# Attention row sums: second-half key sums moved from the Vector engine to accumulating DMAs, with a twelve-slot, half-major exponential ring

A Trainium2 kernel in raw Bass, reviewed for correctness before it was run.

## The reference

~~~python
import numpy as np
import jax
import jax.numpy as jnp
def _softmax(x, axis=-1):
    return jax.nn.softmax(x, axis=axis)
def _gelu(x):
    return jax.nn.gelu(x, approximate=True)
def _silu(x):
    return jax.nn.silu(x)
def _sigmoid(x):
    return jax.nn.sigmoid(x)
def _layernorm(x, axis=-1, eps=1e-5):
    m = jnp.mean(x, axis=axis, keepdims=True)
    v = jnp.var(x, axis=axis, keepdims=True)
    return (x - m) / jnp.sqrt(v + eps)
def _scatter_add(tgt, idx, src, axis=0):
    return tgt.at[idx].add(src)
def _segment_sum(src, seg, n):
    return jax.ops.segment_sum(src, seg, n)
kernel_name = 'mk_conv_seq_d1_conv_nchw64_aabca4'
def setup_inputs(seed: int = 0):
    np.random.seed(seed)
    _w = jnp.asarray
    def _rec_inputs():
        import jax
        import jax.numpy as jnp
        _gk = jax.random.key(seed)
        x = -0.0009438 + 1 * jax.random.normal(jax.random.fold_in(_gk, 1), (2, 64, 96, 96), jnp.float32)
        return x
    x = _rec_inputs()
    def _L0_conv_setup():
        import jax, jax.numpy as jnp
        import numpy as np
        from jax import lax
        EPS = 1e-05
        def group_norm1(x, g, b):
            mu = jnp.mean(x, axis=(1, 2, 3), keepdims=True)
            var = jnp.var(x, axis=(1, 2, 3), keepdims=True)
            xn = (x - mu) * lax.rsqrt(var + EPS)
            return xn * g[None, :, None, None] + b[None, :, None, None]
        def dwconv(x, w, b):
            C = x.shape[1]
            k = w.shape[-1]
            p = k // 2
            out = lax.conv_general_dilated(x, w, (1, 1), [(p, p), (p, p)], dimension_numbers=('NCHW', 'OIHW', 'NCHW'), feature_group_count=C)
            return out + b[None, :, None, None]
        def conv1x1(x, w, b):
            return jnp.einsum('oc,bchw->bohw', w, x) + b[None, :, None, None]
        key = jax.random.key(seed)
        ks = jax.random.split(key, 10)
        B, C, H, W = (2, 64, 96, 96)
        s = 0.05
        return {'x': jax.random.normal(ks[0], (B, C, H, W), jnp.float32), 'n1_g': jnp.ones((C,), jnp.float32), 'n1_b': jnp.zeros((C,), jnp.float32), 'w3': jax.random.normal(ks[1], (C, 1, 3, 3), jnp.float32) * s, 'b3': jnp.zeros((C,), jnp.float32), 'w5': jax.random.normal(ks[2], (C, 1, 5, 5), jnp.float32) * s, 'b5': jnp.zeros((C,), jnp.float32), 'w7': jax.random.normal(ks[3], (C, 1, 7, 7), jnp.float32) * s, 'b7': jnp.zeros((C,), jnp.float32), 'gate_w': jax.random.normal(ks[4], (C, C), jnp.float32) * s, 'gate_b': jnp.zeros((C,), jnp.float32), 'proj_w': jax.random.normal(ks[5], (C, C), jnp.float32) * s, 'proj_b': jnp.zeros((C,), jnp.float32), 'n2_g': jnp.ones((C,), jnp.float32), 'n2_b': jnp.zeros((C,), jnp.float32), 'q_w': jax.random.normal(ks[6], (C, C), jnp.float32) * s, 'q_b': jnp.zeros((C,), jnp.float32), 'k_w': jax.random.normal(ks[7], (C, C), jnp.float32) * s, 'k_b': jnp.zeros((C,), jnp.float32), 'v_w': jax.random.normal(ks[8], (C, C), jnp.float32) * s, 'v_b': jnp.zeros((C,), jnp.float32)}
    _L0_conv_all = _L0_conv_setup()
    _L0_conv_in = {k: v for k, v in _L0_conv_all.items() if k in ('n1_g', 'n1_b', 'w3', 'b3', 'w5', 'b5', 'w7', 'b7', 'gate_w', 'gate_b', 'proj_w', 'proj_b', 'n2_g', 'n2_b', 'q_w', 'q_b', 'k_w', 'k_b', 'v_w', 'v_b', )}
    del _L0_conv_all
    return {
        "x": x,
        "L0_conv_n1_g": _L0_conv_in["n1_g"],
        "L0_conv_n1_b": _L0_conv_in["n1_b"],
        "L0_conv_w3": _L0_conv_in["w3"],
        "L0_conv_b3": _L0_conv_in["b3"],
        "L0_conv_w5": _L0_conv_in["w5"],
        "L0_conv_b5": _L0_conv_in["b5"],
        "L0_conv_w7": _L0_conv_in["w7"],
        "L0_conv_b7": _L0_conv_in["b7"],
        "L0_conv_gate_w": _L0_conv_in["gate_w"],
        "L0_conv_gate_b": _L0_conv_in["gate_b"],
        "L0_conv_proj_w": _L0_conv_in["proj_w"],
        "L0_conv_proj_b": _L0_conv_in["proj_b"],
        "L0_conv_n2_g": _L0_conv_in["n2_g"],
        "L0_conv_n2_b": _L0_conv_in["n2_b"],
        "L0_conv_q_w": _L0_conv_in["q_w"],
        "L0_conv_q_b": _L0_conv_in["q_b"],
        "L0_conv_k_w": _L0_conv_in["k_w"],
        "L0_conv_k_b": _L0_conv_in["k_b"],
        "L0_conv_v_w": _L0_conv_in["v_w"],
        "L0_conv_v_b": _L0_conv_in["v_b"],
    }
def reference(x, L0_conv_n1_g, L0_conv_n1_b, L0_conv_w3, L0_conv_b3, L0_conv_w5, L0_conv_b5, L0_conv_w7, L0_conv_b7, L0_conv_gate_w, L0_conv_gate_b, L0_conv_proj_w, L0_conv_proj_b, L0_conv_n2_g, L0_conv_n2_b, L0_conv_q_w, L0_conv_q_b, L0_conv_k_w, L0_conv_k_b, L0_conv_v_w, L0_conv_v_b):
    import jax
    import jax.numpy as jnp
    def _L0_conv_ref(x, n1_g, n1_b, w3, b3, w5, b5, w7, b7, gate_w, gate_b, proj_w, proj_b, n2_g, n2_b, q_w, q_b, k_w, k_b, v_w, v_b):
        import jax, jax.numpy as jnp
        import numpy as np
        from jax import lax
        EPS = 1e-05
        def group_norm1(x, g, b):
            mu = jnp.mean(x, axis=(1, 2, 3), keepdims=True)
            var = jnp.var(x, axis=(1, 2, 3), keepdims=True)
            xn = (x - mu) * lax.rsqrt(var + EPS)
            return xn * g[None, :, None, None] + b[None, :, None, None]
        def dwconv(x, w, b):
            C = x.shape[1]
            k = w.shape[-1]
            p = k // 2
            out = lax.conv_general_dilated(x, w, (1, 1), [(p, p), (p, p)], dimension_numbers=('NCHW', 'OIHW', 'NCHW'), feature_group_count=C)
            return out + b[None, :, None, None]
        def conv1x1(x, w, b):
            return jnp.einsum('oc,bchw->bohw', w, x) + b[None, :, None, None]
        B, C, H, W = x.shape
        h = group_norm1(x, n1_g, n1_b)
        f = dwconv(h, w3, b3) + dwconv(h, w5, b5) + dwconv(h, w7, b7)
        g = jax.nn.sigmoid(conv1x1(f, gate_w, gate_b))
        x = x + conv1x1(f * g, proj_w, proj_b)
        h = group_norm1(x, n2_g, n2_b)
        N = H * W
        q = conv1x1(h, q_w, q_b).reshape(B, C, N).transpose(0, 2, 1)
        k = conv1x1(h, k_w, k_b).reshape(B, C, N)
        v = conv1x1(h, v_w, v_b).reshape(B, C, N).transpose(0, 2, 1)
        scale = C ** (-0.5)
        attn = jax.nn.softmax(jnp.einsum('bnc,bcm->bnm', q, k) * scale, axis=-1)
        out = jnp.einsum('bnm,bmc->bnc', attn, v)
        out = out.transpose(0, 2, 1).reshape(B, C, H, W)
        return x + out
    def _gn(v, G=32, eps=1e-5):
        B_, C_, H_, W_ = v.shape
        g = v.reshape(B_, G, C_ // G, H_, W_)
        m = jnp.mean(g, axis=(2, 3, 4), keepdims=True)
        s = jnp.var(g, axis=(2, 3, 4), keepdims=True)
        return ((g - m) / jnp.sqrt(s + eps)).reshape(v.shape)
    def _ln_c(v, eps=1e-6):
        m = jnp.mean(v, axis=1, keepdims=True)
        s = jnp.var(v, axis=1, keepdims=True)
        return (v - m) / jnp.sqrt(s + eps)
    def _ln_t(v, eps=1e-5):
        m = jnp.mean(v, axis=-1, keepdims=True)
        s = jnp.var(v, axis=-1, keepdims=True)
        return (v - m) / jnp.sqrt(s + eps)
    def _to_tokens(v):
        B_, C_, H_, W_ = v.shape
        return v.reshape(B_, C_, H_ * W_).transpose(0, 2, 1)
    def _from_tokens(t, like):
        B_, C_, H_, W_ = like.shape
        return t.transpose(0, 2, 1).reshape(B_, C_, H_, W_)
    x = _L0_conv_ref(x, L0_conv_n1_g, L0_conv_n1_b, L0_conv_w3, L0_conv_b3, L0_conv_w5, L0_conv_b5, L0_conv_w7, L0_conv_b7, L0_conv_gate_w, L0_conv_gate_b, L0_conv_proj_w, L0_conv_proj_b, L0_conv_n2_g, L0_conv_n2_b, L0_conv_q_w, L0_conv_q_b, L0_conv_k_w, L0_conv_k_b, L0_conv_v_w, L0_conv_v_b)
    return x
_drawn_inputs = setup_inputs
def setup_inputs(seed=0):
    import zlib
    import numpy as np
    out = dict(_drawn_inputs(seed))
    spreads = {'L0_conv_n1_g': (1.0, 0.6),
     'L0_conv_n1_b': (0.0, 0.8),
     'L0_conv_b3': (0.0, 0.365),
     'L0_conv_b5': (0.0, 0.359),
     'L0_conv_b7': (0.0, 0.417),
     'L0_conv_gate_b': (0.0, 0.8),
     'L0_conv_proj_b': (0.0, 0.1),
     'L0_conv_n2_g': (1.0, 0.6),
     'L0_conv_n2_b': (0.0, 0.1),
     'L0_conv_q_b': (0.0, 0.8),
     'L0_conv_k_b': (0.0, 0.8),
     'L0_conv_v_b': (0.0, 0.1)}
    factors = {'L0_conv_gate_w': 6.101, 'L0_conv_q_w': 5.974, 'L0_conv_k_w': 5.855}
    for name, (base, spread) in spreads.items():
        noise = np.random.default_rng([zlib.crc32(name.encode()), seed]).standard_normal(out[name].shape)
        drawn = base * np.exp(spread * noise) if base else spread * noise
        out[name] = jnp.asarray(drawn.astype(out[name].dtype))
    for name, factor in factors.items():
        out[name] = (out[name] * factor).astype(out[name].dtype)
    return out
~~~

## The kernel before

This version passed the check below.

Parts that the change does not touch are left out, as marked.

~~~python
from contextlib import ExitStack
import numpy as np
import concourse.bass as bass
from concourse import mybir
F32 = mybir.dt.float32
F16 = mybir.dt.float16
ALU = mybir.AluOpType
ACT = mybir.ActivationFunctionType
AX = mybir.AxisListType
RMAX = bass.bass_isa.ReduceOp.max
B, C, H, W = 2, 64, 96, 96
P = 128
N = H * W
HR = H // 2
NHALF = HR * W
EPS = 1e-5
CH = 512
HCH = CH // 2
NCH = NHALF // CH
NBLK = N // CH
NPAIR = N // (2 * P)
NQT = CH // P
NVIS = NQT * NCH
GP = 4
NG = NPAIR // GP
NSLOT = 8
H_ACT, H_DVE = 2, 3
KW = 7
PAD = KW // 2
WINDOWS, GRP = 4, 32
WROWS = H // WINDOWS
WIN = WROWS + 2 * PAD
BIAS_ROW = WIN
XW = W + 2 * PAD
GROUPS, COLS = 4, 4
NK = C // GROUPS
NSET = NK // COLS
WN = WINDOWS * W
TAP_COLS = NK * KW
BAND_ROWS = 4
BAND_GROUPS = WROWS // BAND_ROWS
K_ROWS = KW + 1
AHEAD = 4
ROW_SUMS = 6
RECS = 8
SEEDED = (0, 1)
QK_TOP = 2.0 ** 14
ROUNDING = 1.0 + 2.0 ** -10
ONE = 2.0 ** 14
M_ROW = 1.0 / (ONE * 64)
def program(nc, x, x_rows, conv_w, per_row, per_channel, matrices, matrices_t, out):
    with ExitStack() as ctx:
        def sb(name, shape, dt=F32):
            return ctx.enter_context(nc.sbuf_tensor(name, shape, dt))
        def sem(name):
            return ctx.enter_context(nc.semaphore(name))
        def flat(t):
            return t.rearrange("p a b -> p (a b)")
        f_dram = nc.dram_tensor("f_scratch", (B, C, N), F32, kind="Internal").ap()
# ... lines 60 to 68 left out
        wT = sb("wT", [P, 5, P])
        WG, WP, WV, WQ, WK = range(5)
        wstat = sb("wstat", [P, 6])
        wmax = sb("wmax", [P, 6])
        xs = sb("xs", [P, NHALF])
        f = sb("f", [P, NHALF])
        vals = sb("vals", [P, NHALF])
        N_XR, N_BANDS = B * NK * WINDOWS * XW, TAP_COLS * WROWS
        N_E, N_Q = NSLOT * 2 * CH, NHALF
        arena = sb("arena", [P, N_E + 2 * N_Q + NHALF])
        xr = arena[:, 0:N_XR].rearrange("p (b k w x) -> p b k w x", b=B, k=NK, w=WINDOWS)
        bands = arena[:, N_XR:N_XR + N_BANDS].rearrange("p (m r) -> p m r", r=WROWS)
        E = arena[:, 0:N_E].rearrange("p (s t c) -> p s t c", s=NSLOT, t=2)
        QQ = arena[:, N_E:N_E + N_Q].bitcast(F16).rearrange("p (h n) -> p h n", h=2)
        KK = arena[:, N_E + N_Q:N_E + 2 * N_Q].bitcast(F16).rearrange("p (h n) -> p h n", h=2)
        x1 = arena[:, N_E + 2 * N_Q:N_E + 2 * N_Q + NHALF]
        arena2 = sb("arena2", [P, 2 * GROUPS * WN])
        evac = arena2[:].rearrange("p (s g n) -> p s g n", s=2, g=GROUPS)
        N_QS = 2 * 3 * CH // 2
        QS = arena2[:, 0:N_QS].bitcast(F16).rearrange("p (s k c) -> p s k c", s=2, k=3)
        accA = arena2[:, N_QS:N_QS + 2 * CH].rearrange("p (s c) -> p s c", s=2)
        accB = arena2[:, N_QS + 2 * CH:N_QS + 3 * CH]
        N_SHIFT, N_W = WROWS * GRP, GROUPS * TAP_COLS
        shifts = f[:, 0:N_SHIFT].rearrange("p (r i) -> p r i", r=WROWS)
        wsum = f[:, N_SHIFT:N_SHIFT + N_W]
# ... lines 94 to 103 left out
        spread = sb("spread", [P, 2])
        reach = sb("reach", [P, 2])
        mean_abs = sb("mean_abs", [P, 1])
        grec = sb("grec", [P, 1])
        bnd = sb("bnd", [P, 10])
        one16 = sb("one16", [P, P], F16)
        QM = sb("QM", [P, 2, CH], F16)
        mseed = sb("mseed", [P, 2, CH])
        mxp = sb("mxp", [P, NQT, NCH])
        m4 = sb("m4", [P, NQT])
        negm = sb("negm", [P, NQT, P], F16)
        accS = sb("accS", [P, CH])
        pva = sb("pva", [P, HCH])
        pvb = sb("pvb", [P, HCH])
        pvt = sb("pvt", [P, HCH])
        rsum = sb("rsum", [P, HCH])
        rec = sb("rec", [P, HCH])
        xst = sb("xst", [P, 2, HCH])
        ot = sb("ot", [P, 2, HCH])
        V = vals[:].rearrange("p (t h c) -> p t h c", h=2, c=C)
        T = E[:, 0:2, :, :].rearrange("p a b c -> p (a b) c")
        gs = E[:, 2:4, :, :].rearrange("p a b c -> p (a b) c")
        QH, QL, KH, KL = QQ[:, 0, :], QQ[:, 1, :], KK[:, 0, :], KK[:, 1, :]
        ps = ctx.enter_context(nc.psum_tensor("ps", [P, 8, CH], F32))
        S_BANK, MX_BANK, ACC_BANK, SUM_BANK = 0, 4, 6, 7
        GS_PAIRS = 4
        STAT_BANK = 3
        STAT1_BANK = (7, 3)
        PROJ_BANK = 2
        prm_in = sem("prm_in")
        mat_in = sem("mat_in")
        x_ready = sem("x_ready")
        xr_in = [[sem(f"xr_in{b}{q}") for q in range(NSET)] for b in range(B)]
        cw_in = sem("cw_in")
# ... lines 138 to 184 left out
        mx_free = sem("mx_free")
        nm_ready = sem("nm_ready")
        mb_ready = sem("mb_ready")
        m_ready = sem("m_ready")
        mseed_ready = sem("mseed_ready")
        seeded = sem("seeded")
        s_ready = sem("s_ready")
        e_ready = sem("e_ready")
        pv_free = sem("pv_free")
        adda_free = sem("adda_free")
        addb_free = sem("addb_free")
        accb_out = sem("accb_out")
        sum_ready = sem("sum_ready")
        rs_ready = sem("rs_ready")
        rs_copied = sem("rs_copied")
        rec_ready = sem("rec_ready")
        pv_summed = sem("pv_summed")
        acc_free = sem("acc_free")
        xst_ready = [sem("xst_ready0"), sem("xst_ready1")]
        o_ready = sem("o_ready")
        o_stored = [sem("o_stored0"), sem("o_stored1")]
        QK_CHUNKS = [(0, 0)] + [(1, c) for c in range(NCH)] + [(0, c) for c in range(1, NCH)]
        ITEMS = QK_CHUNKS + [(2, g) for g in range(NCH)]
        LOOK = 3
        LATE = 2
        ITEM_BANK = (2, 3, 6)
        FIRST_MX = (0, 4)
# ... lines 212 to 214 left out
        BESIDE = 2 * NSET - 2
        def conv_bank(s):
            return 4 if s >= BESIDE else 4 * (s % 2)
        def blk(b, j):
            return NBLK * b + j
        def slot_of(par, p):
            return (NPAIR * par + p) % NSLOT
        def is_seeded(b, p):
            return b in SEEDED and p % 2 == 1 and p >= 3
        SEEDS = sum(is_seeded(SEEDED[0], p) for p in range(NPAIR))
        def seeds_before(b, j, p):
            return SEEDS * (NBLK * SEEDED.index(b) + j) + sum(is_seeded(b, q) for q in range(p))
        def pair0(b, j):
            return NPAIR * blk(b, j)
        block = ctx.enter_context(nc.Block())
        @block.sync
        def _(sp):
            def load_x(b):
                for h in (0, 1):
                    sp.dma_start(xs[C * h:C * h + C, :], x[b, :, h * NHALF:(h + 1) * NHALF]).then_inc(x_ready, 16)
            def load_rows(b):
                for q in range(NSET):
                    at = slice(COLS * q, COLS * q + COLS)
                    sp.dma_start(xr[:, b, at, :, :], x_rows[b, :, at, :, :]).then_inc(xr_in[b][q], 16)
            def put_convolved(b, q):
                s = NSET * b + q
                sp.wait_ge(conv_out, s + 1)
# ... lines 242 to 258 left out
            for h in (0, 1):
                at = slice(C * h, C * h + C)
                sp.dma_start(wT[at, :, at], matrices_t[:, :, :]).then_inc(mat_in, 16)
                sp.dma_start(wnat[at, :, at], matrices[:, :, :]).then_inc(nat_in, 16)
            load_x(0)
            sp.wait_ge(bands_ps, BAND_GROUPS)
# ... lines 265 to 272 left out
            for q in range(NSET - 1):
                put_convolved(1, q)
            def stage_queries(at, half):
                for part, of in ((0, QH), (1, QL)):
                    for h in (0, 1):
                        sp.dma_start(QS[C * h:C * h + C, half, part, :], of[C * half:C * half + C, bass.ds(at, CH)]
                                     ).then_inc(qs_in[half], 16)
            def stage_max_queries(at, half):
                for h in (0, 1):
                    sp.dma_start(QM[C * h:C * h + C, half, :], QH[C * half:C * half + C, bass.ds(at, CH)]
                                 ).then_inc(qm_in[half], 16)
            def first_queries(b):
# ... lines 285 to 290 left out
                stage_queries(0, 0)
            def pixels(at, half, h):
                return bass.ds(at + half * NHALF + h * HCH, HCH)
            def attend(b, i, par, store, queries=True, max_queries=True):
# ... lines 295 to 310 left out
                if store:
                    store_out(b, i - 1, before, par)
            def store_out(b, i, at, par):
                sp.wait_ge(o_ready, blk(b, 2 * i + par) + 2)
                for h in (0, 1):
                    sp.dma_start(out[b, :, pixels(at, par, h)], ot[C * h:C * h + C, par, :]
# ... lines 317 to 338 left out
            for par in (0, 1):
                sp.wait_ge(o_stored[par], 32 * (B * NBLK // 2 + 1))
        @block.gpsimd
        def _(pool):
            band = shifts[0:K_ROWS, :, :]
            nc.gpsimd.memset(band, 0.0).then_inc(pool_step, 1)
            nc.gpsimd.memset(ident[:], 0.0).then_inc(pool_step, 1)
            nc.gpsimd.memset(ones[:], 1.0).then_inc(const_ready, 1)
            nc.gpsimd.memset(flat(wT[:]), 0.0).then_inc(const_ready, 1)
            nc.gpsimd.memset(flat(wnat), 0.0).then_inc(const_ready, 1)
            pool.wait_ge(pool_step, 2)
            nc.gpsimd.affine_select(out=band, in_=band, compare_op=ALU.not_equal, fill=1.0, base=0,
                                    pattern=[[-1, WROWS], [1, GRP]], channel_multiplier=-1).then_inc(pool_step, 1)
            pool.wait_ge(pool_step, 3)
            nc.gpsimd.affine_select(out=band, in_=band, compare_op=ALU.is_ge, fill=0.0, base=KW - 1,
                                    pattern=[[0, WROWS], [0, GRP]], channel_multiplier=-1).then_inc(pool_step, 1)
            pool.wait_ge(pool_step, 4)
            last = shifts[0:K_ROWS, :, BIAS_ROW]
            nc.gpsimd.affine_select(out=last, in_=last, compare_op=ALU.not_equal, fill=1.0, base=-KW,
                                    pattern=[[0, WROWS]], channel_multiplier=1).then_inc(shifts_ready, 1)
            pool.wait_ge(shifts_ready, 1)
            nc.gpsimd.affine_select(out=ident[:], in_=ident[:], compare_op=ALU.not_equal, fill=1.0, base=0,
                                    pattern=[[-1, P]], channel_multiplier=1).then_inc(const_ready, 1)
            nc.gpsimd.memset(one16[:], ONE).then_inc(const_ready, 1)
            nc.gpsimd.sem_inc(adda_free, NSLOT)
            pool.wait_ge(wstat_ready, 1)
            nc.gpsimd.partition_all_reduce(wmax[:], wstat[:], P, RMAX).then_inc(wmax_ready, 1)
            pool.wait_ge(core_ready, 1)
            for k in range(NSET):
                for e, w in enumerate((0, WINDOWS - 1)):
                    pool.wait_ge(rows_scaled, NK + COLS * (k + 1))
                    at = xr[:, 1, COLS * k:COLS * k + COLS, w, PAD:PAD + W]
                    nc.gpsimd.tensor_tensor(at, at, edges[:, e:e + 1].unsqueeze(2).to_broadcast([P, COLS, W]), ALU.mult
                                            ).then_inc(xr_ready, 1)
            def add_a(n, p):
                e = E[:, slot_of(n % 2, p), 0, :]
                pool.wait_ge(e_ready, NPAIR * n + p + 2)
                pool.wait_ge(adda_free, NSLOT + NPAIR * n + p)
                nc.gpsimd.tensor_tensor(accA[:, n % 2, :], accA[:, n % 2, :], e, ALU.add).then_inc(adda_free, 1)
            def first_a(n):
                pool.wait_ge(e_ready, NPAIR * n + 3)
                nc.gpsimd.tensor_tensor(accA[:, n % 2, :], E[:, slot_of(n % 2, 0), 0, :], E[:, slot_of(n % 2, 1), 0, :],
                                        ALU.add).then_inc(adda_free, 2)
            def total(n):
                pool.wait_ge(adda_free, NSLOT + NPAIR * (n + 1))
                pool.wait_ge(accb_out, n + 1)
                if n:
                    pool.wait_ge(rs_ready, n)
                nc.gpsimd.tensor_tensor(accS[:], accA[:, n % 2, :], accB[:], ALU.add).then_inc(sum_ready, 1)
            def fill_source(n):
                pool.wait_ge(m_ready, n + 1)
                nc.gpsimd.tensor_scalar(mseed[:, n % 2, :], QS[:, n % 2, 2, :], ONE * C, None, ALU.mult).then_inc(mseed_ready, 1)
            def attend(b, j):
                n = blk(b, j)
                fill_source(n)
                first_a(n)
                if j:
                    total(n - 1)
                for p in range(2, NPAIR):
                    add_a(n, p)
                    if j and p == 12:
                        pool.wait_ge(acc_free, 4 * n)
                        if n > 1:
                            pool.wait_ge(o_ready, n)
                        nc.gpsimd.tensor_tensor(pvt[:], pva[:], pvb[:], ALU.add).then_inc(pv_summed, 1)
                    if j and p == 28:
                        pool.wait_ge(rec_ready, RECS * n)
                        pool.wait_ge(pv_summed, n)
                        nc.gpsimd.tensor_tensor(pvt[:], pvt[:], rec[:], ALU.mult).then_inc(norm_done, 1)
            for b in range(B):
                for c in range(NCH):
                    pool.wait_ge(sig_ready, NCH * b + c + 1)
                    at = f[:, c * CH:(c + 1) * CH]
                    nc.gpsimd.tensor_tensor(at, at, gs[:, c % 3, :], ALU.mult).then_inc(fg_ready, 1)
                pool.wait_ge(spread_ready, b + 1)
                nc.gpsimd.partition_all_reduce(reach[:], spread[:], P, RMAX).then_inc(reach_ready, 1)
                for c, (which, chunk) in enumerate(QK_CHUNKS):
                    n = 2 * NCH * b + c
                    cols = slice(chunk * CH, (chunk + 1) * CH)
                    hi, lo = ((QH, QL), (KH, KL))[which]
                    pool.wait_ge(t_ready, n + 1)
                    pool.wait_ge(hi_ready, n + 1)
                    nc.gpsimd.tensor_tensor(lo[:, cols], T[:, c % 4, :], hi[:, cols], ALU.subtract).then_inc(lo_ready, 1)
                for j in range(NBLK):
                    attend(b, j)
# ... lines 424 to 426 left out
                else:
                    pool.wait_ge(acc_free, 4 * (n + 1))
                    pool.wait_ge(o_ready, n + 1)
                    nc.gpsimd.tensor_tensor(pvt[:], pva[:], pvb[:], ALU.add).then_inc(pv_summed, 1)
        @block.scalar
        def _(act):
            act.sem_inc(e_ready, 1)
            def exponentials(n, p):
                m = NPAIR * n + p
                buf = p % 2
                act.wait_ge(s_ready, m + 1)
                act.wait_ge(pv_free, m + 1)
                act.wait_ge(adda_free, m + 1)
                act.wait_ge(addb_free, m + 1)
                nc.scalar.activation(flat(E[:, slot_of(n % 2, p), :, :]),
                                     flat(ps[:, S_BANK + 2 * buf:S_BANK + 2 * buf + 2, :]),
                                     ACT.Exp, scale=bnd[:, 6:7]).then_inc(e_ready, 1)
            def move_pv(n, parts=((0, 0), (0, 1), (1, 0), (1, 1))):
                act.wait_ge(pv_free, NSLOT + NPAIR * (n + 1))
                if n:
                    act.wait_ge(pv_summed, n)
                for k, h in parts:
                    nc.scalar.activation((pva, pvb)[k][C * h:C * h + C, :],
                                         ps[C * k:C * k + C, ACC_BANK, h * HCH:(h + 1) * HCH], ACT.Copy).then_inc(acc_free, 1)
            def copy_row_sums(n, bank):
                act.wait_ge(rs_ready, n + 1)
                if n:
                    act.wait_ge(rec_ready, RECS * n)
                nc.scalar.activation(rsum[:], ps[:, bank, 0:HCH], ACT.Copy).then_inc(rs_copied, 1)
            def widen_maxima(n):
# ... lines 457 to 461 left out
            def place_maxima(n):
                act.wait_ge(mb_ready, n + 1)
                nc.scalar.activation(QS[:, n % 2, 2, :], ps[:, S_BANK, :], ACT.Copy).then_inc(m_ready, 1)
            def seed(b, j, p):
                n = blk(b, j)
                act.wait_ge(mseed_ready, n + 1)
                act.wait_ge(e_ready, NPAIR * n + p)
                nc.scalar.activation(ps[:, S_BANK + 2:S_BANK + 4, :], mseed[:, n % 2, :].unsqueeze(1).to_broadcast([P, 2, CH]), ACT.Copy
                                     ).then_inc(seeded, 1)
# ... lines 471 to 496 left out
                                     ps[:, i, 0:BAND_ROWS * TAP_COLS].rearrange("p (r m) -> p r m", r=BAND_ROWS), ACT.Copy
                                     ).then_inc(bands_out, 1)
            for i in range(BAND_GROUPS):
                take_bands(i)
            for b in range(B):
                root(b)
                act.wait_ge(aff_ready, b + 1)
                for k in range(NK):
                    scale_rows(b, k)
            for b in range(B):
                if b:
                    act.wait_ge(adda_free, NSLOT + pair0(b, 0) - GS_PAIRS)
                    act.wait_ge(addb_free, NSLOT + pair0(b, 0) - GS_PAIRS)
                for c in range(NCH):
                    n = NCH * b + c
                    act.wait_ge(gate_ready, n + 1)
                    if c >= 3:
                        act.wait_ge(fg_ready, n - 2)
                    nc.scalar.activation(gs[:, c % 3, :], ps[:, c % 2, :], ACT.Sigmoid,
                                         bias=prm[:, GB:GB + 1]).then_inc(sig_ready, 1)
                    if b and c in (1, 2):
                        move_pv(blk(b, 0) - 1, ((c - 1, 0), (c - 1, 1)))
                    if b and c == 3:
                        copy_row_sums(blk(b, 0) - 1, MX_BANK + 1)
                if b == 0:
# ... lines 522 to 551 left out
                    attend(b, j)
                if b + 1 == B:
                    move_pv(blk(b, NBLK - 1))
        @block.vector
        def _(dve):
            steps = [0]
            def chain(ins):
                steps[0] += 1
                ins.then_inc(dve_step, 1)
                dve.wait_ge(dve_step, steps[0])
            dve.sem_inc(o_ready, 1)
            dve.sem_inc(mx_free, 1)
            dve.sem_inc(addb_free, NSLOT)
            def row_masks():
                chain(nc.vector.tensor_reduce(fold[:], ident[:].rearrange("p (g i) -> p i g", g=GROUPS), AX.X, ALU.add))
                nc.vector.tensor_reduce(edges[:, 0:1], fold[:, 0:PAD], AX.X, ALU.add)
                nc.vector.tensor_reduce(edges[:, 1:2], fold[:, WROWS + PAD:WIN], AX.X, ALU.add)
                chain(nc.vector.tensor_reduce(edges[:, 2:3], fold[:, PAD:PAD + WROWS], AX.X, ALU.add))
                chain(nc.vector.tensor_scalar(edges[:, 0:2], edges[:, 0:2], -1.0, 1.0, ALU.mult, ALU.add))
                nc.vector.tensor_scalar(core[:], ones[:], edges[:, 2:3], None, ALU.mult).then_inc(core_ready, 1)
            def joint_kernel():
                dve.wait_ge(cw_in, 16)
                r = slice(0, K_ROWS)
                chain(nc.vector.tensor_tensor(wsum[r, :], wraw[r, 0, :], wraw[r, 1, :], ALU.add))
                nc.vector.tensor_tensor(wsum[r, :], wsum[r, :], wraw[r, 2, :], ALU.add).then_inc(wsum_ready, 1)
            def weight_norms():
                dve.wait_ge(nat_in, 32)
# ... lines 579 to 587 left out
            def moments(n, share, gamma=None):
# ... lines 589 to 596 left out
                chain(nc.vector.scalar_tensor_tensor(out=tot[:, 1:2], in0=ps[:, bank, 2:3], scalar=share,
                                                     in1=tot[:, 1:2], op0=ALU.mult, op1=ALU.add))
                nc.vector.tensor_scalar(var[:, 0:1], tot[:, 1:2], EPS, None, ALU.add).then_inc(var_ready, 1)
                dve.wait_ge(root_ready, n + 1)
                chain(nc.vector.reciprocal(tot[:, 1:2], var[:, 1:2]))
# ... lines 602 to 609 left out
            def norm(n, gamma, beta):
                moments(n, 1.0 / P, gamma)
                nc.vector.scalar_tensor_tensor(out=aff[:, 1:2], in0=aff[:, 0:1], scalar=tot[:, 0:1], in1=prm[:, beta:beta + 1],
                                               op0=ALU.mult, op1=ALU.add).then_inc(aff_ready, 1)
            def row_stats(b):
                for k in range(NK):
# ... lines 616 to 618 left out
                dve.wait_ge(bn1_done, NK * (b + 1))
                nc.vector.bn_aggr(mv[:], flat(bn1[:])).then_inc(st_in, 1)
            def row_norm(b):
                dve.wait_ge(rowp_in, 16)
                moments(b, 1.0 / H)
                chain(nc.vector.tensor_scalar(aff1[:, b, 0, :], rowp[:, 0, :], tot[:, 1:2], None, ALU.mult))
                nc.vector.scalar_tensor_tensor(out=aff1[:, b, 1, :], in0=aff1[:, b, 0, :], scalar=tot[:, 0:1],
                                               in1=rowp[:, 1, :], op0=ALU.mult, op1=ALU.add).then_inc(aff_ready, 1)
            def mask_rows(k):
                dve.wait_ge(rows_scaled, COLS * (k + 1))
                for e, w in enumerate((0, WINDOWS - 1)):
                    at = xr[:, 0, COLS * k:COLS * k + COLS, w, PAD:PAD + W]
                    nc.vector.tensor_scalar(at, at, edges[:, e:e + 1], None, ALU.mult).then_inc(xr_ready, 1)
            def take_convolved(s):
                dve.wait_ge(conv_ps, s + 1)
                if s >= 2:
                    dve.wait_ge(f_out[s % 2], 16 * COLS * (s // 2))
                nc.vector.tensor_copy(evac[:, s % 2, :, :], ps[:, conv_bank(s):conv_bank(s) + 4, 0:WN]).then_inc(conv_out, 1)
            def reduce_max(m, v, bank=MX_BANK):
                if v == 0 and m:
                    dve.wait_ge(m4_done, m // NVIS)
                dve.wait_ge(mx_ready, m + 1)
                nc.vector.reduce_max(flat(mxp[:])[:, v:v + 1], flat(ps[:, bank:bank + 2, :]), AX.X).then_inc(mx_free, 1)
            def maxima(n):
                dve.wait_ge(mx_free, 1 + NVIS * (n + 1))
                if n:
                    dve.wait_ge(nm_ready, n)
                nc.vector.reduce_max(m4[:], mxp[:], AX.X).then_inc(m4_done, 1)
            def add_b(n, p):
                e = E[:, slot_of(n % 2, p), 1, :]
                dve.wait_ge(e_ready, NPAIR * n + p + 2)
                if p == 1:
                    nc.vector.tensor_tensor(ps[:, SUM_BANK, :], E[:, slot_of(n % 2, 0), 1, :], e, ALU.add).then_inc(addb_free, 2)
                else:
                    dve.wait_ge(addb_free, NSLOT + NPAIR * n + p)
                    nc.vector.tensor_tensor(ps[:, SUM_BANK, :], ps[:, SUM_BANK, :], e, ALU.add).then_inc(addb_free, 1)
            def sums_out(n):
                dve.wait_ge(addb_free, NSLOT + NPAIR * (n + 1))
                if n:
                    dve.wait_ge(sum_ready, n)
                nc.vector.tensor_copy(accB[:], ps[:, SUM_BANK, :]).then_inc(accb_out, 1)
                dve.wait_ge(accb_out, n + 1)
            def reciprocals(n, k):
                dve.wait_ge(rs_copied, n + 1)
                if n:
                    dve.wait_ge(norm_done, n)
                at = slice(k * HCH // RECS, (k + 1) * HCH // RECS)
                nc.vector.reciprocal(rec[:, at], rsum[:, at]).then_inc(rec_ready, 1)
            def move_last_pv(n):
                dve.wait_ge(pv_free, NSLOT + NPAIR * (n + 1))
                if n:
                    dve.wait_ge(pv_summed, n)
                nc.vector.tensor_copy(pvb[C:P, :], ps[C:P, ACC_BANK, HCH:CH]).then_inc(acc_free, 1)
            def sum_pv(n):
                dve.wait_ge(acc_free, 4 * (n + 1))
                dve.wait_ge(o_ready, n + 1)
                nc.vector.tensor_tensor(pvt[:], pva[:], pvb[:], ALU.add).then_inc(pv_summed, 1)
            def normalize(n):
                dve.wait_ge(rec_ready, RECS * (n + 1))
                dve.wait_ge(pv_summed, n + 1)
                nc.vector.tensor_tensor(pvt[:], pvt[:], rec[:], ALU.mult).then_inc(norm_done, 1)
            def write_out(b, j):
# ... lines 681 to 685 left out
                nc.vector.scalar_tensor_tensor(out=ot[:, j % 2, :], in0=pvt[:], scalar=prm[:, VB:VB + 1],
                                               in1=xst[:, j % 2, :], op0=ALU.add, op1=ALU.add).then_inc(o_ready, 1)
            def attend(b, j):
                n = blk(b, j)
                if j:
                    move_last_pv(n - 1)
                for p in range(NPAIR):
                    if p < NPAIR - AHEAD:
                        if j + 1 < NBLK:
                            if j:
                                reduce_max(NVIS * (n + 1) + AHEAD + p, AHEAD + p)
                            else:
                                v = p + p // 8
                                reduce_max(NVIS * (n + 1) + v, v)
                    elif j + 2 < NBLK:
                        v = p - (NPAIR - AHEAD)
                        reduce_max(NVIS * (n + 2) + v, v)
                    if p + 1 < NPAIR:
                        add_b(n, p + 1)
                    if j == 0 and p < NPAIR - AHEAD and p % 8 == 7:
                        reduce_max(NVIS * (n + 1) + p + p // 8 + 1, p + p // 8 + 1)
                    if p == NPAIR - AHEAD - 1 and j + 1 < NBLK:
                        maxima(n + 1)
                    if j:
                        if 11 <= p < 11 + 2 * RECS and p % 2:
                            reciprocals(n - 1, (p - 11) // 2)
                        if p == 32:
                            write_out(b, j - 1)
                sums_out(n)
            joint_kernel()
            dve.wait_ge(const_ready, 4)
            row_masks()
            row_stats(0)
            row_norm(0)
            for k in range(NSET):
                mask_rows(k)
            row_stats(1)
            take_convolved(0)
            row_norm(1)
            nc.vector.tensor_copy(ident16[:], ident[:]).then_inc(const_ready, 1)
            weight_norms()
            for s in range(1, BESIDE):
                take_convolved(s)
            for b in range(B):
                def x1_stats(c):
                    dve.wait_ge(x1_ready, NCH * b + c + 1)
                    at = x1[:, c * CH:(c + 1) * CH]
                    nc.vector.bn_stats(bn[:, c, :], at).then_inc(bn_done, 1)
                for c in range(NCH):
                    n = NCH * b + c
# ... lines 736 to 739 left out
                    nc.vector.scalar_tensor_tensor(out=at, in0=ps[:, PROJ_BANK + c % 2, :], scalar=prm[:, PB:PB + 1],
                                                   in1=xs[:, c * CH:(c + 1) * CH], op0=ALU.add,
                                                   op1=ALU.add).then_inc(x1_ready, 1)
                    if c:
                        x1_stats(c - 1)
# ... lines 745 to 753 left out
                dve.wait_ge(bn_done, NCH * (b + 1))
                nc.vector.bn_aggr(mv[:], flat(bn[:])).then_inc(st_in, 1)
                nc.vector.tensor_reduce(spread[:, 0:1], flat(bn[:])[:, 1:NCH * 6:3], AX.X, ALU.max, apply_absolute_value=True)
                nc.vector.tensor_reduce(spread[:, 1:2], flat(bn[:])[:, 2:NCH * 6:3], AX.X, ALU.max).then_inc(x1_spread, 1)
                norm(B + b, G2, B2)
                def normalize_x1(first, last):
                    at = slice(first * CH, last * CH)
                    nc.vector.tensor_scalar(f[:, at], x1[:, at], aff[:, 0:1], aff[:, 1:2], ALU.mult, ALU.add).then_inc(h_dve, 1)
                dve.wait_ge(aff_ready, B + b + 1)
                normalize_x1(H_ACT, H_ACT + H_DVE)
# ... lines 764 to 788 left out
            dve.wait_ge(norm_done, n)
            nc.vector.reciprocal(rec[:], ps[:, MX_BANK + 1, 0:HCH]).then_inc(rec_ready, RECS)
            normalize(n)
            write_out(B - 1, NBLK - 1)
        @block.tensor
        def _(pe):
            pe.sem_inc(pv_free, NSLOT)
            def stats(n, of, bank=STAT_BANK, between=None):
                pe.wait_ge(st_in, n + 1)
                nc.tensor.matmul(ps[:, bank, 0:2], of[:], mv[:], start=True, stop=True).then_inc(st_ps, 1)
                if between is not None:
                    between()
                pe.wait_ge(st_in, n + 2)
                nc.tensor.matmul(ps[:, bank, 2:3], of[:], dev[:, 1:2], start=True, stop=True).then_inc(st_ps, 1)
            def scores(par, p, peers, seeds=None):
                if peers is not None:
                    pe.wait_ge(e_ready, peers + 1)
                keys = slice(p * P, (p + 1) * P)
                terms = ((KH[:, keys], 0), (KL[:, keys], 0), (KH[:, keys], 1), (one16[:], 2))
                if seeds is not None:
                    pe.wait_ge(seeded, seeds)
                    terms = terms[:3]
                for k, (of, part) in enumerate(terms):
                    for t in (0, 1):
                        rows = slice(C * t, C * t + C)
                        a = nc.tensor.matmul(ps[:, S_BANK + 2 * (p % 2) + t, :], of[rows], QS[rows, par, part, :],
                                             start=(k == 0 and seeds is None), stop=(k == len(terms) - 1),
                                             skip_group_check=True)
                a.then_inc(s_ready, 1)
            def weigh(par, p, n):
                pe.wait_ge(e_ready, n + 2)
                for t in (0, 1):
                    a = nc.tensor.matmul(ps[C * t:C * t + C, ACC_BANK, :], V[:, p, t, :], E[:, slot_of(par, p), t, :],
                                         start=(p == 0), stop=(p == NPAIR - 1), skip_group_check=True)
                a.then_inc(pv_free, 1)
            def max_scores(half, qt, kc, m, bank=MX_BANK):
                for t in (0, 1):
                    rows = slice(C * t, C * t + C)
                    a = nc.tensor.matmul(ps[:, bank + t, :], QM[rows, half, qt * P:(qt + 1) * P],
                                         KH[rows, kc * CH:(kc + 1) * CH], start=True, stop=True)
                a.then_inc(mx_ready, 1)
            def spread_maxima(n):
                pe.wait_ge(nm_ready, n + 1)
                for q in range(NQT):
                    for h in (0, 1):
# ... lines 834 to 836 left out
            def row_sums_of_parts(n, bank):
                pe.wait_ge(accb_out, n + 1)
                for h in (0, 1):
                    nc.tensor.matmul(ps[C * h:C * h + C, bank, 0:HCH], ones[:, 0:C],
                                     accB[:, h * HCH:(h + 1) * HCH], start=True, stop=False)
                pe.wait_ge(adda_free, NSLOT + NPAIR * (n + 1))
                for h in (0, 1):
                    a = nc.tensor.matmul(ps[C * h:C * h + C, bank, 0:HCH], ones[:, 0:C],
                                         accA[:, n % 2, h * HCH:(h + 1) * HCH], start=False, stop=True)
                a.then_inc(rs_ready, 1)
            def row_sums(n, bank):
                pe.wait_ge(sum_ready, n + 1)
                for h in (0, 1):
                    a = nc.tensor.matmul(ps[C * h:C * h + C, bank, 0:HCH], ones[:, 0:C],
                                         accS[:, h * HCH:(h + 1) * HCH], start=True, stop=True)
                a.then_inc(rs_ready, 1)
            def attend(b, i, par, first=False, looks=2):
# ... lines 854 to 869 left out
                for p in range(0, NPAIR, 2):
# ... lines 871 to 889 left out
                    if p == ROW_SUMS and not first:
                        pe.wait_ge(e_ready, n0 + p + 4)
                        row_sums(n - 1, S_BANK)
                    if p == NPAIR - 4 and looks:
                        pe.wait_ge(e_ready, n0 + p + 4)
                        spread_maxima(n + 1)
                    if first and looks and p < NPAIR - AHEAD and p % 8 == 6:
# ... lines 897 to 1024 left out
def kernel(**inputs):
# ... lines 1026 to 1030 left out
    columns = [np.tile(raw[n], 2)[:, None] for n in both]
# ... lines 1032 to 1057 left out
    for name, a in given.items():
        arrays[f"in_{name}"] = a = np.ascontiguousarray(a)
        args.append(nc.dram_tensor(f"in_{name}", a.shape, mybir.dt.from_np(a.dtype), kind="ExternalInput").ap())
    out = nc.dram_tensor("out", (B, C, N), F32, kind="ExternalOutput").ap()
# ... lines 1062 to 1065 left out
~~~

## The change

The change relieves the Vector engine of adding every second-half exponential tile in all but the last query block of each batch. Pool-queue DMAs now add pairs of adjacent slots into two accumulators, `accD[:, 0]` and `accD[:, 1]`, and the Vector engine folds these into `accB` once per block. The ring `E` grows to 12 slots so that DMA latency is hidden, and its layout becomes half-major so that two slots form one contiguous 1024-element row. The row-sum, reciprocal, normalise and store steps move later in the following block to match.

~~~diff
--- before.py
+++ after.py
@@ -22,9 +22,9 @@
 NQT = CH // P
 NVIS = NQT * NCH
 GP = 4
 NG = NPAIR // GP
-NSLOT = 8
+NSLOT = 12
 H_ACT, H_DVE = 2, 3
 KW = 7
 PAD = KW // 2
 WINDOWS, GRP = 4, 32
@@ -40,9 +40,13 @@
 BAND_ROWS = 4
 BAND_GROUPS = WROWS // BAND_ROWS
 K_ROWS = KW + 1
 AHEAD = 4
-ROW_SUMS = 6
+ROW_SUMS = 12
+LASTS = NBLK - 1
+DUMP_AFTER = (8, 9, 11, 12, 14, 15, 17, 18, 20, 21, 23, 25, 27, 29, 31, 33, 35, 35)
+NDUMP = len(DUMP_AFTER)
+DUMPS_SUMMED = 6
 RECS = 8
 SEEDED = (0, 1)
 QK_TOP = 2.0 ** 14
 ROUNDING = 1.0 + 2.0 ** -10
@@ -77,9 +81,9 @@
         N_E, N_Q = NSLOT * 2 * CH, NHALF
         arena = sb("arena", [P, N_E + 2 * N_Q + NHALF])
         xr = arena[:, 0:N_XR].rearrange("p (b k w x) -> p b k w x", b=B, k=NK, w=WINDOWS)
         bands = arena[:, N_XR:N_XR + N_BANDS].rearrange("p (m r) -> p m r", r=WROWS)
-        E = arena[:, 0:N_E].rearrange("p (s t c) -> p s t c", s=NSLOT, t=2)
+        E = arena[:, 0:N_E].rearrange("p (t s c) -> p t s c", s=NSLOT, t=2)
         QQ = arena[:, N_E:N_E + N_Q].bitcast(F16).rearrange("p (h n) -> p h n", h=2)
         KK = arena[:, N_E + N_Q:N_E + 2 * N_Q].bitcast(F16).rearrange("p (h n) -> p h n", h=2)
         x1 = arena[:, N_E + 2 * N_Q:N_E + 2 * N_Q + NHALF]
         arena2 = sb("arena2", [P, 2 * GROUPS * WN])
@@ -112,18 +116,19 @@
         mxp = sb("mxp", [P, NQT, NCH])
         m4 = sb("m4", [P, NQT])
         negm = sb("negm", [P, NQT, P], F16)
         accS = sb("accS", [P, CH])
+        accD = sb("accD", [P, 2, 2 * CH])
         pva = sb("pva", [P, HCH])
         pvb = sb("pvb", [P, HCH])
         pvt = sb("pvt", [P, HCH])
         rsum = sb("rsum", [P, HCH])
         rec = sb("rec", [P, HCH])
         xst = sb("xst", [P, 2, HCH])
         ot = sb("ot", [P, 2, HCH])
         V = vals[:].rearrange("p (t h c) -> p t h c", h=2, c=C)
-        T = E[:, 0:2, :, :].rearrange("p a b c -> p (a b) c")
-        gs = E[:, 2:4, :, :].rearrange("p a b c -> p (a b) c")
+        T = E[:, 0, 0:4, :]
+        gs = E[:, 1, 0:4, :]
         QH, QL, KH, KL = QQ[:, 0, :], QQ[:, 1, :], KK[:, 0, :], KK[:, 1, :]
         ps = ctx.enter_context(nc.psum_tensor("ps", [P, 8, CH], F32))
         S_BANK, MX_BANK, ACC_BANK, SUM_BANK = 0, 4, 6, 7
         GS_PAIRS = 4
@@ -193,8 +198,9 @@
         pv_free = sem("pv_free")
         adda_free = sem("adda_free")
         addb_free = sem("addb_free")
         accb_out = sem("accb_out")
+        dumped = [sem("dumped0"), sem("dumped1")]
         sum_ready = sem("sum_ready")
         rs_ready = sem("rs_ready")
         rs_copied = sem("rs_copied")
         rec_ready = sem("rec_ready")
@@ -225,8 +231,10 @@
         def seeds_before(b, j, p):
             return SEEDS * (NBLK * SEEDED.index(b) + j) + sum(is_seeded(b, q) for q in range(p))
         def pair0(b, j):
             return NPAIR * blk(b, j)
+        def dumps_before(b, j, g):
+            return 16 * (NDUMP // 2 * (LASTS * b + j) + g // 2)
         block = ctx.enter_context(nc.Block())
         @block.sync
         def _(sp):
             def load_x(b):
@@ -370,16 +378,28 @@
                     at = xr[:, 1, COLS * k:COLS * k + COLS, w, PAD:PAD + W]
                     nc.gpsimd.tensor_tensor(at, at, edges[:, e:e + 1].unsqueeze(2).to_broadcast([P, COLS, W]), ALU.mult
                                             ).then_inc(xr_ready, 1)
             def add_a(n, p):
-                e = E[:, slot_of(n % 2, p), 0, :]
+                e = E[:, 0, slot_of(n % 2, p), :]
                 pool.wait_ge(e_ready, NPAIR * n + p + 2)
                 pool.wait_ge(adda_free, NSLOT + NPAIR * n + p)
                 nc.gpsimd.tensor_tensor(accA[:, n % 2, :], accA[:, n % 2, :], e, ALU.add).then_inc(adda_free, 1)
             def first_a(n):
                 pool.wait_ge(e_ready, NPAIR * n + 3)
-                nc.gpsimd.tensor_tensor(accA[:, n % 2, :], E[:, slot_of(n % 2, 0), 0, :], E[:, slot_of(n % 2, 1), 0, :],
+                nc.gpsimd.tensor_tensor(accA[:, n % 2, :], E[:, 0, slot_of(n % 2, 0), :], E[:, 0, slot_of(n % 2, 1), :],
                                         ALU.add).then_inc(adda_free, 2)
+            def dump(b, j, g):
+                n, k = blk(b, j), g % 2
+                at = slot_of(n % 2, 2 * g)
+                pool.wait_ge(e_ready, NPAIR * n + 2 * g + 3)
+                if g >= 2:
+                    pool.wait_ge(dumped[k], dumps_before(b, j, g))
+                    pool.dma_start(accD[:, k, :], E[:, 1, at:at + 2, :].rearrange("p s c -> p (s c)"), accum_op=ALU.add
+                                   ).then_inc(dumped[k], 16)
+                else:
+                    if n:
+                        pool.wait_ge(accb_out, n)
+                    pool.dma_start(accD[:, k, :], E[:, 1, at:at + 2, :].rearrange("p s c -> p (s c)")).then_inc(dumped[k], 16)
             def total(n):
                 pool.wait_ge(adda_free, NSLOT + NPAIR * (n + 1))
                 pool.wait_ge(accb_out, n + 1)
                 if n:
@@ -391,18 +411,22 @@
             def attend(b, j):
                 n = blk(b, j)
                 fill_source(n)
                 first_a(n)
-                if j:
-                    total(n - 1)
                 for p in range(2, NPAIR):
                     add_a(n, p)
+                    if j < LASTS:
+                        for g in range(NDUMP):
+                            if DUMP_AFTER[g] == p:
+                                dump(b, j, g)
+                    if j and p == DUMPS_SUMMED + 2:
+                        total(n - 1)
                     if j and p == 12:
                         pool.wait_ge(acc_free, 4 * n)
                         if n > 1:
                             pool.wait_ge(o_ready, n)
                         nc.gpsimd.tensor_tensor(pvt[:], pva[:], pvb[:], ALU.add).then_inc(pv_summed, 1)
-                    if j and p == 28:
+                    if j and p == 33:
                         pool.wait_ge(rec_ready, RECS * n)
                         pool.wait_ge(pv_summed, n)
                         nc.gpsimd.tensor_tensor(pvt[:], pvt[:], rec[:], ALU.mult).then_inc(norm_done, 1)
             for b in range(B):
@@ -436,11 +460,17 @@
                 buf = p % 2
                 act.wait_ge(s_ready, m + 1)
                 act.wait_ge(pv_free, m + 1)
                 act.wait_ge(adda_free, m + 1)
-                act.wait_ge(addb_free, m + 1)
-                nc.scalar.activation(flat(E[:, slot_of(n % 2, p), :, :]),
-                                     flat(ps[:, S_BANK + 2 * buf:S_BANK + 2 * buf + 2, :]),
+                if m >= NSLOT:
+                    was, q = divmod(m - NSLOT, NPAIR)
+                    b, j = divmod(was, NBLK)
+                    if j < LASTS:
+                        act.wait_ge(dumped[q // 2 % 2], dumps_before(b, j, q // 2) + 16)
+                    else:
+                        act.wait_ge(addb_free, NPAIR * b + q + 1)
+                nc.scalar.activation(E[:, :, slot_of(n % 2, p), :],
+                                     ps[:, S_BANK + 2 * buf:S_BANK + 2 * buf + 2, :],
                                      ACT.Exp, scale=bnd[:, 6:7]).then_inc(e_ready, 1)
             def move_pv(n, parts=((0, 0), (0, 1), (1, 0), (1, 1))):
                 act.wait_ge(pv_free, NSLOT + NPAIR * (n + 1))
                 if n:
@@ -505,9 +535,9 @@
                     scale_rows(b, k)
             for b in range(B):
                 if b:
                     act.wait_ge(adda_free, NSLOT + pair0(b, 0) - GS_PAIRS)
-                    act.wait_ge(addb_free, NSLOT + pair0(b, 0) - GS_PAIRS)
+                    act.wait_ge(addb_free, NPAIR * b - GS_PAIRS)
                 for c in range(NCH):
                     n = NCH * b + c
                     act.wait_ge(gate_ready, n + 1)
                     if c >= 3:
@@ -560,9 +590,8 @@
                 ins.then_inc(dve_step, 1)
                 dve.wait_ge(dve_step, steps[0])
             dve.sem_inc(o_ready, 1)
             dve.sem_inc(mx_free, 1)
-            dve.sem_inc(addb_free, NSLOT)
             def row_masks():
                 chain(nc.vector.tensor_reduce(fold[:], ident[:].rearrange("p (g i) -> p i g", g=GROUPS), AX.X, ALU.add))
                 nc.vector.tensor_reduce(edges[:, 0:1], fold[:, 0:PAD], AX.X, ALU.add)
                 nc.vector.tensor_reduce(edges[:, 1:2], fold[:, WROWS + PAD:WIN], AX.X, ALU.add)
@@ -643,18 +672,26 @@
                 dve.wait_ge(mx_free, 1 + NVIS * (n + 1))
                 if n:
                     dve.wait_ge(nm_ready, n)
                 nc.vector.reduce_max(m4[:], mxp[:], AX.X).then_inc(m4_done, 1)
-            def add_b(n, p):
-                e = E[:, slot_of(n % 2, p), 1, :]
+            def add_b(b, n, p):
+                e = E[:, 1, slot_of(n % 2, p), :]
                 dve.wait_ge(e_ready, NPAIR * n + p + 2)
                 if p == 1:
-                    nc.vector.tensor_tensor(ps[:, SUM_BANK, :], E[:, slot_of(n % 2, 0), 1, :], e, ALU.add).then_inc(addb_free, 2)
+                    nc.vector.tensor_tensor(ps[:, SUM_BANK, :], E[:, 1, slot_of(n % 2, 0), :], e, ALU.add).then_inc(addb_free, 2)
                 else:
-                    dve.wait_ge(addb_free, NSLOT + NPAIR * n + p)
+                    dve.wait_ge(addb_free, NPAIR * b + p)
                     nc.vector.tensor_tensor(ps[:, SUM_BANK, :], ps[:, SUM_BANK, :], e, ALU.add).then_inc(addb_free, 1)
-            def sums_out(n):
-                dve.wait_ge(addb_free, NSLOT + NPAIR * (n + 1))
+            def sum_dumps(b, j):
+                n = blk(b, j)
+                for k in (0, 1):
+                    dve.wait_ge(dumped[k], dumps_before(b, j + 1, 0))
+                chain(nc.vector.tensor_tensor(accD[:, 0, :], accD[:, 0, :], accD[:, 1, :], ALU.add))
+                if n:
+                    dve.wait_ge(sum_ready, n)
+                nc.vector.tensor_tensor(accB[:], accD[:, 0, 0:CH], accD[:, 0, CH:2 * CH], ALU.add).then_inc(accb_out, 1)
+            def sums_out(b, n):
+                dve.wait_ge(addb_free, NPAIR * (b + 1))
                 if n:
                     dve.wait_ge(sum_ready, n)
                 nc.vector.tensor_copy(accB[:], ps[:, SUM_BANK, :]).then_inc(accb_out, 1)
                 dve.wait_ge(accb_out, n + 1)
@@ -699,20 +736,23 @@
                                 reduce_max(NVIS * (n + 1) + v, v)
                     elif j + 2 < NBLK:
                         v = p - (NPAIR - AHEAD)
                         reduce_max(NVIS * (n + 2) + v, v)
-                    if p + 1 < NPAIR:
-                        add_b(n, p + 1)
+                    if j == LASTS and p + 1 < NPAIR:
+                        add_b(b, n, p + 1)
+                    if j and p == DUMPS_SUMMED:
+                        sum_dumps(b, j - 1)
                     if j == 0 and p < NPAIR - AHEAD and p % 8 == 7:
                         reduce_max(NVIS * (n + 1) + p + p // 8 + 1, p + p // 8 + 1)
                     if p == NPAIR - AHEAD - 1 and j + 1 < NBLK:
                         maxima(n + 1)
                     if j:
-                        if 11 <= p < 11 + 2 * RECS and p % 2:
-                            reciprocals(n - 1, (p - 11) // 2)
-                        if p == 32:
+                        if ROW_SUMS + 5 <= p < ROW_SUMS + 5 + 2 * RECS and p % 2:
+                            reciprocals(n - 1, (p - ROW_SUMS - 5) // 2)
+                        if p == 35:
                             write_out(b, j - 1)
-                sums_out(n)
+                if j == LASTS:
+                    sums_out(b, n)
             joint_kernel()
             dve.wait_ge(const_ready, 4)
             row_masks()
             row_stats(0)
@@ -817,9 +857,9 @@
                 a.then_inc(s_ready, 1)
             def weigh(par, p, n):
                 pe.wait_ge(e_ready, n + 2)
                 for t in (0, 1):
-                    a = nc.tensor.matmul(ps[C * t:C * t + C, ACC_BANK, :], V[:, p, t, :], E[:, slot_of(par, p), t, :],
+                    a = nc.tensor.matmul(ps[C * t:C * t + C, ACC_BANK, :], V[:, p, t, :], E[:, t, slot_of(par, p), :],
                                          start=(p == 0), stop=(p == NPAIR - 1), skip_group_check=True)
                 a.then_inc(pv_free, 1)
             def max_scores(half, qt, kc, m, bank=MX_BANK):
                 for t in (0, 1):
~~~

## The check

The check is the build for the chip, then a run in the instruction-level simulator with its race detector on. The run must end, and the outputs must be finite and agree with the reference within bounds. The ways it can end:

A. it passes
B. a data race: two accesses to the same memory (SBUF, PSUM or DRAM) that nothing orders, a PSUM bank conflict among them
C. a semaphore race: a wait that different increments can meet, or an increment or clear that is not ordered with a wait and can change what the wait sees
D. deadlock or hang: instructions wait on each other for ever, whether the build finds the cycle, the simulator stops, or the run times out
E. NaN or inf turns up in an output or on the way
F. wrong values: finite, but they differ from the reference by more than the check allows
G. a read of memory that was never written or still holds another tile's data, or an access out of bounds
H. the build refuses the kernel: no space, an operand or instruction that the hardware rules do not allow, or a check of the builder such as low-precision accumulation
I. the chip stops the program with an error

## The review, before the run

**Ring order.** `slot_of` now reduces to `p % 12`, since 36 % 12 = 0. Dump `g` covers an even slot and its successor, so `at:at + 2` never wraps.
- The ACT write of pair m reuses the slot of m-12. It waits for `adda_free` (Pool), `pv_free` (PE), and either `dumped` or `addb_free`.
- `dumps_before(b, j, q // 2) + 16` is exactly the completion of the dump holding q: nine per accumulator per block, 17 blocks per batch.
- In the last block the Vector engine adds 36 tiles (2 + 34 × 1). `NPAIR * b + q + 1` matches the counter, whose NSLOT seed was removed.

**accD.**
- Dumps with g ≥ 2 wait for the previous dump on the same accumulator.
- Dumps 0 and 1 overwrite after `pool.wait_ge(accb_out, n)`. `sum_dumps` gives that after both reads, with its in-place add chained first.
- One DMA is in flight per semaphore, and all thresholds are multiples of 16.
- Accumulating DMAs must use the Pool queue (the Trainium skill, "DMA: Bandwidth & Descriptors"), and these do.

**accB and accS.** `accb_out` rises 17 times from `sum_dumps` and once from `sums_out`, so it is still n+1 after block n. Rewriting `accB` waits for `sum_ready`, whose `total` waited for the earlier `accb_out`.

**Deadlock.**
- Every `DUMP_AFTER[g]` is at least 2g+1, so no dump waits for an exponential later than Pool's position.
- Exp 12 needs dump 0 (after add 8), exp 14 dump 1 (after 9), exp 24 dump 6 (after 17), exp 34 dump 11 (after 25). Each is issued before Pool needs that exp. Dumps 12 to 17 serve pairs 0 to 11 of the next block.
- For j > 0, dump 0 of block n waits for the Vector engine at p=6, which waits for the previous block's dumps, an older `sum_ready`, early maxima and, in `move_last_pv`, PE's last `weigh` of the previous block and an older `pv_summed`. Exps 0 to 11 need nothing from block n's dumps.
- `total(n-1)` follows at Pool p=8, row sums at PE p=12, reciprocals at p=17 to 31, Pool's multiply at 33 and `write_out` at 35. The order is consistent.
- Moving `write_out` from 32 to 35 puts no new query staging ahead of it. The first lookahead `reduce_max` for n+2 already preceded it.

**Aliases.**
- `T` keeps offsets 0 to 2047. `gs` moves to 6144, and its used slices end at 7680.
- That range covers the tail of `xr[:, 0, 15]` and `xr[:, 1, 0..2]`, which are conv sets 3 and 4. Set 4 uses banks 0 to 3, which the gate needs, so it precedes the first sigmoid.
- Sets 6 and 7 read from 9792 up, clear of `gs`.
- `QQ` now starts at 12288, over `xr[:, 1, 14..15]` and the bands. Set 7 must therefore precede the first query chunk. Formerly `KH` chunk 0 already overlapped `xr[:, 1, 15]`, so it had to precede the second item.
- For batch 1, `gs` and `T` occupy slots 0 to 3, last used by pairs 24 to 27. The waits cover 32 pairs.

**Space.** `arena` is 104,448 bytes and `accD` 8,192 bytes per partition. The visible tensors total about 201,700 bytes against roughly 212,992 usable (the Trainium skill, "SBUF — State Buffer"). About 11 KB remains for the hidden small tensors, which should fit.

**Shapes and numerics.** The Exp output and input are both [128, 2, 512]. `weigh` and `add_b` use the new index order. Dumps 0 and 1 are plain copies, so nothing uninitialised is accumulated. All sums stay fp32; only their order changes.

**Least trust.** The elided ACT and PE lines around the row sums. They must follow `ROW_SUMS` for `copy_row_sums` and the `rs_copied` wait. A literal left at the old position would make ACT wait for `rs_ready` before exponentials that PE needs at p=12. The named constant makes that unlikely. The SBUF margin comes next.

A 0.80, B 0.06, C 0.02, D 0.06, E 0.01, F 0.02, G 0.01, H 0.02, I 0.00

Forecast: A.

## The result

The version passed the check. It also gave the right result on a Trainium2 chip.

## Which parts matter

Each of these was run through the same check:

- the change without its part at lines 395 to 442 (from `if j:`) of the kernel before: was refused by the build ("AssertionError: activation free size mismatch: AP[0] has 6144 elements per partition, AP[1] has 1024 elements per partition /   line 451, in program: @block.scalar /   line 572, in _: attend(b, j)")

## Why

The check passed, so nothing below is a fault; these are the places where one could have sat.

**Layout of `E`.** The ring is now `"p (t s c) -> p t s c"`, and every user had to swap its two indices. The one run with a part left out bears on this. With the old Pool loop and the old `exponentials`, the build stopped at "activation free size mismatch: AP[0] has 6144 elements per partition, AP[1] has 1024". The old index picks a whole half, 12 × 512 = 6144, where the PSUM side gives 1024. Since the build stopped there, that run says nothing about the dump schedule.

**Slot reuse.** Exponential m writes the slot of m - 12. Besides `adda_free` and `pv_free` it waits for `dumps_before(b, j, q // 2) + 16`. Each accumulator takes nine dumps per block in 17 blocks per batch, so that value is the end of the very dump that reads the slot. When pair m - 12 lies in a batch's last block, it waits instead for `NPAIR * b + q + 1` on `addb_free`, which 2 + 34 × 1 increments bring to 36 per batch. That count is right only because the seed `dve.sem_inc(addb_free, NSLOT)` went. Kept, it would let ACT overwrite a slot up to 12 additions early.

**Dump schedule.** Dump g needs pair 2g + 1, and exponential 12 + 2g needs dump g. So `DUMP_AFTER[g]` must be below 2g + 12; at 2g + 1 or later, the dump also waits for no exponential ahead of Pool's own position. All 18 entries meet both bounds; the tightest against the upper one is dump 0, 8 against 12. Were dump 0 placed after p = 12, Pool's `add_a(n, 12)` would come before it in code order. That add waits for exponential 12, which waits for dump 0, so neither would move (not run).

**`accD`.** For g ≥ 2, `pool.wait_ge(dumped[k], dumps_before(b, j, g))` lets the previous dump on that accumulator land first. Without it an addition could be lost. Dumps 0 and 1 are plain copies that start a new sum, so no unwritten bytes are added to. They wait for `accb_out` n, raised only after the Vector engine has read both rows. `sum_dumps` waits for all nine dumps on each semaphore, and its in-place add goes through `chain` before the second add reads it.

**`accB`, `accS` and the chain of later steps.** `sum_dumps` rewrites `accB` after `sum_ready` n, hence after `total` has read the old value. In a block with j > 0 the order is Vector p = 6, Pool `total` at p = 8, PE row sums at p = 12, eight reciprocals at odd p from 17 to 31, Pool multiply at 33, `write_out` at 35. PE first waits there for `e_ready` at `n0 + p + 4`, that is exponential 14 if `n0`, whose definition is left out, is the block's first pair. Outside a batch's last block that needs dump 1, which Pool issues after p = 9, behind the Vector engine's p = 6; in the last block it needs the Vector engine's addition of pair 2 instead, made at p = 1.

**Aliases and space.** `T` holds floats 0 to 2047, `gs` is used from 6144 to 7679, and `QQ` begins at 12288. `T` keeps its old place; `gs` and `QQ` cover other parts of `xr` than before. The build's acceptance settles the space.

**Not settled.** The lines that order the convolution sets before the first `gs` and `QQ` writes are left out, as are the ACT and PE lines around the row sums. The pass shows that they hold in the simulated run; it does not show which wait does it. No run removes a single wait, so the need for each is read from the code.

## On a chip

The simulator pass alone would leave open how a chip treats the gap between an accumulating DMA's read and its write; the Trainium skill, "DMA: Bandwidth & Descriptors", says another write landing in that gap is lost and only the completion semaphore orders the two. The `dumped` waits in the code close that gap, and the stated right result on a Trainium2 chip agrees with them; repeated runs and other DMA timings are not shown.

## The review in hindsight

The forecast was right. The deciding step was pairing each dump with the exponential that needs its slot: "Exp 12 needs dump 0 (after add 8), exp 14 dump 1 (after 9)". With the exact `dumps_before` count, that closed both the slot race and the Pool–ACT cycle.

Two gaps are real but small. The lower bound on `DUMP_AFTER` was claimed for every entry, while the upper bound, below 2g + 12, was shown on four entries, follows for dumps 12 to 17 from their serving the next block, and was not shown for the other eight; the printed tuple lets all 18 be checked.

In "The waits cover 32 pairs" only the Pool and Vector readers were counted. PE also reads both halves of those slots in `weigh`, and the two waits printed at that place do not name `pv_free`. What orders PE's reads before the `gs` writes should have been listed as open; it may come from the gate matmuls' place in PE's order, in lines left out.

"Least trust" was put on left-out lines, which is fair, and the space estimate agrees with the build.

## What to carry to other kernels

When a reader of a ring moves from an engine to a DMA, recompute the slot-free wait from the number of completions, and check any seed of the old counter against the new thresholds. Check a static issue table against both bounds: the data it needs exists, and the issuer never first waits for something that needs the slot. Put a full-count wait between each two DMAs into one accumulator, the plain copy that starts each sum included, and check that this copy waits until the old sum has been read. When a buffer's axes are swapped, change every index together; here the build refused a version that kept old indices.
